# A change to a kernel

A Trainium2 kernel in raw Bass. Each change is traced through the code before it is run; then its result is given, and at the end why.

## The inputs

The reference program's inputs, by name, type and shape:

~~~text
L0_attn_x: float32 [4, 1024, 128]
L0_attn_norm_w: float32 [128]
L0_attn_in_proj_w: float32 [512, 128]
L0_attn_conv_w: float32 [256, 4]
L0_attn_conv_b: float32 [256]
L0_attn_x_proj_w: float32 [48, 256]
L0_attn_dt_proj_w: float32 [256, 16]
L0_attn_dt_proj_b: float32 [256]
L0_attn_A_log: float32 [256, 16]
L0_attn_D: float32 [256]
L0_attn_out_proj_w: float32 [128, 256]
L0_attn_norm_f_w: float32 [128]
L0_ffn_W1: float32 [8, 128, 512]
L0_ffn_b1: float32 [8, 512]
L0_ffn_W2: float32 [8, 512, 128]
L0_ffn_b2: float32 [8, 128]
L0_ffn_gate_W: float32 [128, 8]
L0_ffn_shared_W: float32 [128, 128]
L0_ffn_shared_b: float32 [128]
L0_ffn_gamma: float32 [128]
L0_ffn_beta: float32 [128]
L1_attn_Wq: float32 [16, 128, 8]
L1_attn_bq: float32 [16, 8]
L1_attn_Wk: float32 [16, 128, 8]
L1_attn_bk: float32 [16, 8]
L1_attn_Wv: float32 [16, 128, 8]
L1_attn_bv: float32 [16, 8]
L1_attn_Wo: float32 [128, 128]
L1_attn_bo: float32 [128]
L1_ffn_router_w: float32 [128, 64]
L1_ffn_w1: float32 [64, 128, 128]
L1_ffn_w2: float32 [64, 64, 128]
~~~

## The kernel

This version passes the check below. Parts that the changes do not touch are left out, as marked.

~~~python
from contextlib import ExitStack
import numpy as np
import concourse.bass as bass
from concourse import mybir
F32 = mybir.dt.float32
F32R = mybir.dt.float32r
BF16 = mybir.dt.bfloat16
I32 = mybir.dt.int32
U32 = mybir.dt.uint32
ALU = mybir.AluOpType
ACT = mybir.ActivationFunctionType
AX = mybir.AxisListType
P = 128
T = 4096
BATCH = 4
SEQ = T // BATCH
CH = 512
NCH = T // CH
EPS = 1e-5
LN_EXP = "natural_log_exp_and_others"
# ... lines 21 to 41 left out
        for lo in range(0, rows.shape[0], step):
# ... lines 43 to 45 left out
def mamba_front(nc, io, keep):
    XN, U, DT, G, XT = keep["XN"], keep["U"], keep["DT"], keep["G"], keep["XT"]
    with ExitStack() as ctx:
        sb = lambda n, s, d=F32: ctx.enter_context(nc.sbuf_tensor("a_" + n, s, d))
        sem = lambda n: ctx.enter_context(nc.semaphore(n))
        bank = lambda n: ctx.enter_context(nc.psum_tensor(n, [P, CH], F32))
# ... lines 52 to 56 left out
        L = sb("L", [P, 2, 2, CH])
# ... lines 58 to 69 left out
        eps, one, ident, selw = keep["eps"], keep["one"], keep["ident"], keep["selw"]
# ... lines 71 to 74 left out
        s_w = sem("a_weights")
# ... lines 76 to 98 left out
        s_l = sem("a_ln_dt")
# ... lines 100 to 111 left out
        def _(sp):
            for b in range(BATCH):
                cols = slice(b * SEQ, (b + 1) * SEQ)
# ... lines 115 to 220 left out
        def _(dve):
# ... lines 222 to 228 left out
            def conv(b, h):
# ... lines 230 to 232 left out
                for k in range(TAPS):
                    for c in range(2):
# ... lines 235 to 238 left out
                        else:
                            dve.wait_ge(s_tap, i * (2 * TAPS - 2) + 2 * (k - 1) + c + 1)
                            ins = nc.vector.scalar_tensor_tensor(out=out, in0=src, scalar=conv_w[:, c, k:k + 1],
# ... lines 242 to 321 left out
def mamba_scan(nc, io, keep):
# ... lines 323 to 327 left out
    with ExitStack() as ctx:
        sb = lambda n, s, d=F32: ctx.enter_context(nc.sbuf_tensor("s_" + n, s, d))
        sem = lambda n: ctx.enter_context(nc.semaphore(n))
        bank = lambda n: ctx.enter_context(nc.psum_tensor(n, [P, CH], F32))
        sel = sb("sel", [P, 2 * NST, P], F32R)
        ident, selw = keep["ident"], keep["selw"]
# ... lines 334 to 347 left out
        ps_y = [bank(f"ps_y{c}") for c in range(2)]
        s_w = sem("s_weights")
# ... lines 350 to 365 left out
        s_m, s_mc, s_mi = sem("s_b_spread_early"), sem("s_b_copied"), sem("s_input_by_pool")
# ... lines 367 to 554 left out
def mamba_back(nc, io, keep):
    XN, U, XT, X1 = keep["XN"], keep["U"], keep["XT"], keep["X1"]
    ones, ident, eps = keep["ones"], keep["ident"], keep["eps"]
    with ExitStack() as ctx:
        sb = lambda n, s, d=F32: ctx.enter_context(nc.sbuf_tensor("k_" + n, s, d))
        def sem(n):
            keep["used_too"].append(ctx.enter_context(nc.semaphore("k_" + n)))
            return keep["used_too"][-1]
        banks = lambda n: [ctx.enter_context(nc.psum_tensor(f"k_{n}{k}", [P, CH], F32)) for k in range(2)]
        z_w, out_w, norm_w = keep["back_w"]
        s_w = keep["s_kw"]
# ... lines 566 to 573 left out
        s_z, s_sz, s_g, s_ce, s_o, s_t, s_sq, s_m = (sem(n) for n in (
# ... lines 575 to 589 left out
        def _(act):
# ... lines 591 to 597 left out
            def squares(i, k):
                act.wait_ge(s_t, i + 1)
                if i >= 2:
                    act.wait_ge(s_m, i - 1)
                nc.scalar.activation(SQ[:, k, :], chunk(X1, i), ACT.Square).then_inc(s_sq, 1)
            def inv_rms(i, k):
                act.wait_ge(s_m, i + 1)
# ... lines 605 to 623 left out
        def _(dve):
            nc.vector.tensor_tensor(centre[:], ident[:], ones[:], ALU.subtract).then_inc(s_ce, 1)
# ... lines 626 to 629 left out
            dve.wait_ge(s_w, 48)
# ... lines 631 to 645 left out
        def _(pe):
            pe.wait_ge(s_w, 48)
# ... lines 648 to 661 left out
            def mean_square(i, k):
# ... lines 663 to 665 left out
                nc.tensor.matmul(ps_m[k][:], ones[:], SQ[:, k, :], start=True, stop=True).then_inc(s_m, 1)
# ... lines 667 to 679 left out
        sb = lambda n, s, d=F32: ctx.enter_context(nc.sbuf_tensor("m_" + n, s, d))
# ... lines 681 to 687 left out
NT = T // P
PER = CH // P
E0 = 8
HID = 512
HM = HID // P
BIG = 1e30
GROUPS = ((0, 8), (8, 24), (24, 32))
NGR = len(GROUPS)
GBLK = [2 * (hi - lo) + E0 - 1 for lo, hi in GROUPS]
KMAX = max(hi - lo for lo, hi in GROUPS)
QUADS = [(g, j, min(PER, GBLK[g] - j)) for g in range(NGR) for j in range(0, GBLK[g], PER)]
NQ = len(QUADS)
FIRSTB = [sum(n for _, _, n in QUADS[:q]) for q in range(NQ + 1)]
NBLK = FIRSTB[NQ]
QOF = [q for q in range(NQ) for _ in range(QUADS[q][2])]
GQ = [[q for q in range(NQ) if QUADS[q][0] == g] for g in range(NGR)]
GOF = [next(g for g, (lo, hi) in enumerate(GROUPS) if lo <= t < hi) for t in range(NT)]
# ... lines 705 to 711 stand in the diff
    return ap.unsqueeze(2).broadcast_to([ap.shape[0], ap.shape[1], n])
def row_wide(ap, n):
    return ap.unsqueeze(1).broadcast_to([ap.shape[0], n, ap.shape[1]])
def turns(q, ring):
    return q // ring + 1
def projection_weights(keep):
    flat = keep["over"][:].rearrange("p t e -> p (t e)")
    return [flat[:, j * P:(j + 1) * P] for j in range(3)], flat[:, 3 * P:3 * P + 2], flat[:, 4 * P:5 * P]
def ffn(nc, io, keep):
    X1, X2, X2t, ident = keep["X1"], keep["X2"], keep["X2t"], keep["ident"]
    xs, s_xz = keep["xs"], keep["s_xz"]
    ys = [nc.dram_tensor(f"expert_rows_out{g}", [GBLK[g] * P, P], F32).ap() for g in range(NGR)]
    with ExitStack() as ctx:
        sb = lambda n, s, d=F32: ctx.enter_context(nc.sbuf_tensor("f_" + n, s, d))
        def sem(n):
            keep["used_too"].append(ctx.enter_context(nc.semaphore("f_" + n)))
            return keep["used_too"][-1]
        bank = lambda n: ctx.enter_context(nc.psum_tensor("f_" + n, [P, CH], F32))
        ACC = X2t
        X1t = sb("X1t", [P, NT, P])
        gate_w = sb("gate_w", [P, E0])
        sh_w = sb("sh_w", [P, P])
        sh_b = sb("sh_b", [P, P])
        b2big = sb("b2big", [P, NT // 2, P])
        gamma = sb("gamma", [P, P])
        beta = sb("beta", [P, P])
        L = sb("L", [P, NT, E0])
# ... lines 739 to 745 stand in the diff
        comb = sb("comb", [P, NT, E0])
        combT = sb("combT", [P, 2, P])
# ... lines 748 to 766 stand in the diff
        ended = sb("ended", [1, NBLK, E0])
        eidf = sb("eidf", [1, NBLK])
        eid = sb("eid", [1, NBLK], I32)
# ... lines 770 to 774 left out
        HT = sb("HT", [P, RH, HM, P])
        YB = sb("YB", [P, RY, PER, P])
        YG = sb("YG", [P, RG, 2, P])
        stats = sb("stats", [P, NT, 6])
# ... lines 779 to 784 stand in the diff
        s_w, s_b2, s_z, s_k, s_lg, s_sh, s_tr = (sem(n) for n in (
# ... lines 786 to 793 stand in the diff
        s_ys = [sem(f"rows_stored{r}") for r in range(RY)]
        s_g = keep["s_gathered"]
        s_xt, s_xc, s_h, s_ht, s_y, s_yc = (sem(n) for n in (
            "rows_turned", "rows_copied", "hidden", "hidden_gelu", "expert_out", "out_copied"))
        s_add, s_ln, s_v, s_sq, s_fin, s_x2, s_x2c = (sem(n) for n in (
            "rows_added", "norm", "variance", "root", "x2_token_major", "x2_transposed", "x2_copied"))
# ... lines 800 to 805 stand in the diff
                (gate_w[:], io["gate_w"]), (sh_w[:], io["sh_w"]),
                (sh_b[:], io["sh_b"].rearrange("(a n) -> a n", a=1).broadcast_to([P, P])),
                (gamma[:], io["gamma"].rearrange("(a n) -> a n", a=1).broadcast_to([P, P])),
                (beta[:], io["beta"].rearrange("(a n) -> a n", a=1).broadcast_to([P, P])),
            ):
                sp.dma_start(dst, src).then_inc(s_w, 16)
# ... lines 812 to 814 left out
            for t in range(NT // 2):
                sp.dma_start(b2big[t * E0:(t + 1) * E0, t, :], io["b2"]).then_inc(s_b2, 16)
            def rows_in(q):
                g, j, n = QUADS[q]
                if j == 0:
                    sp.wait_ge(s_sc[g], 16 * 2 * (GROUPS[g][1] - GROUPS[g][0]))
                if q >= RXS:
                    sp.wait_ge(s_xt, q - RXS + 1)
                sp.dma_start(XS[:, q % RXS, 0:n, :], xs[g][j * P:(j + n) * P, :].rearrange("(a p) n -> p a n", p=P)).then_inc(s_xl[q % RXS], 16)
            def weights(k):
# ... lines 825 to 830 stand in the diff
            sp.wait_ge(s_ei, 1)
            for k in range(RW):
# ... lines 833 to 835 left out
            for q in range(NQ):
                for k in range(max(FIRSTB[q], RW), FIRSTB[q + 1]):
# ... lines 838 to 841 left out
            for dst, src in (
                [(w[j], io[n]) for j, n in enumerate(("Wq", "Wk", "Wv"))]
                + [(bias[:, j:j + 1], io[n].rearrange("h (k a) -> (h k) a", a=1)) for j, n in enumerate(("bq", "bk"))]
# ... lines 845 to 848 left out
        def _(pool):
            nc.gpsimd.iota(iota_i[:], pattern=[[0, NT], [1, E0]], base=0, channel_multiplier=0).then_inc(s_k, 1)
            nc.gpsimd.memset(trif[:], 0.0).then_inc(s_k, 1)
# ... lines 852 to 862 stand in the diff
            nc.gpsimd.memset(b2big[:], 0.0).then_inc(s_z, 1)
            pool.wait_ge(s_xz, filled(keep, s_xz))
# ... lines 865 to 871 stand in the diff
                                                in_=X1t[:, t, :], in_offset=None, bounds_check=GBLK[g] * P - 1,
                                                oob_is_err=False).then_inc(s_sc[g], 16)
            def gather(g):
                lo, hi = GROUPS[g]
                for r in range(RY):
                    done = [q for q in range(GQ[g][-1] + 1) if q % RY == r]
                    pool.wait_ge(s_ys[r], 16 * len(done))
                for t in range(lo, hi):
                    if t >= RG:
                        pool.wait_ge(s_add, 2 * PER * ((t - RG) // PER + 1))
                    for r in range(2):
                        pool.indirect_dma_start(out=YG[:, t % RG, r, :], out_offset=None, in_=ys[g],
                                                in_offset=bass.IndirectOffsetOnAxis(ap=idx_s[:, r, t:t + 1].bitcast(U32), axis=0),
                                                bounds_check=GBLK[g] * P - 1, oob_is_err=False).then_inc(s_g[t % RG], 16)
# ... lines 886 to 888 left out
            scatter(2)
            gather(1)
# ... lines 891 to 907 stand in the diff
                if k >= RH:
                    act.wait_ge(s_y, k - RH + 1)
                for m in range(HM):
                    nc.scalar.activation(HT[:, k % RH, m, :], ps_h[k % RH][:, m * P:(m + 1) * P], ACT.Gelu,
                                         bias=b1[:, k % RW, m:m + 1]).then_inc(s_ht, 1)
            def rows_out(q):
                g, j, n = QUADS[q]
# ... lines 915 to 917 left out
            def root(g, nth):
                act.wait_ge(s_v, 2 * g + nth)
                part = rstd[:, GROUPS[g][0]:GROUPS[g][1]]
                nc.scalar.activation(part, part, ACT.Sqrt).then_inc(s_sq, 1)
# ... lines 922 to 932 left out
            for i in range(NCH):
                act.wait_ge(s_x2, i + 1)
                nc.scalar.activation(chunk(X2, i), ps_t[i % 2][:], ACT.Copy).then_inc(s_x2c, 1)
        @block.vector
        def _(dve):
            n = 0
            def link(ins):
                nonlocal n
                n += 1
                ins.then_inc(s_rt, 1)
                dve.wait_ge(s_rt, n)
            def also(ins):
# ... lines 945 to 1019 stand in the diff
                if q >= 2:
                    dve.wait_ge(s_h, FIRSTB[q - 1])
                cols = QUADS[q][2] * P
                nc.vector.tensor_copy(XT[:, q % 2, 0:cols], ps_t[q % 2][:, 0:cols]).then_inc(s_xc, 1)
            def out_copy(q):
                dve.wait_ge(s_y, FIRSTB[q + 1])
                if q >= RY:
                    dve.wait_ge(s_ys[q % RY], 16 * turns(q - RY, RY))
                cols = QUADS[q][2] * P
                nc.vector.tensor_copy(YB[:, q % RY].rearrange("p a n -> p (a n)")[:, 0:cols], ps_y[q % 2][:, 0:cols]).then_inc(s_yc, 1)
# ... lines 1030 to 1039 left out
            def variance(g, done):
                part = slice(*GROUPS[g])
                dve.wait_ge(s_ln, done)
                nc.vector.tensor_scalar(rstd[:, part], mv[:, part, 1], EPS, None, ALU.add).then_inc(s_v, 1)
            def inverse(g, nth):
                part = slice(*GROUPS[g])
                dve.wait_ge(s_sq, 2 * g + nth)
                dve.wait_ge(s_ln, mark(nc.vector.reciprocal(rstd[:, part], rstd[:, part])))
            def combine(i):
                tiles = range(i * PER, (i + 1) * PER)
                g = GOF[i * PER]
                part = slice(i * PER, (i + 1) * PER)
                dve.wait_ge(s_sc[g], 16 * 2 * (GROUPS[g][1] - GROUPS[g][0]))
                mark(nc.vector.tensor_tensor(X1t[:, part, :], X1t[:, part, :], row_wide(beta[:], PER), ALU.add))
                if i == 0:
                    dve.wait_ge(s_a0, NCH)
# ... lines 1056 to 1068 left out
            def residual(g):
                tiles = range(*GROUPS[g])
# ... lines 1071 to 1082 left out
                variance(g, aggregate(tiles, at))
            def normalise(g):
                inverse(g, 2)
                for t in range(*GROUPS[g]):
                    nc.vector.tensor_scalar(ACC[:, t, :], ACC[:, t, :], mv[:, t, 0:1], rstd[:, t:t + 1],
                                            ALU.subtract, ALU.mult).then_inc(s_fin, 1)
            rows_copy(0)
# ... lines 1090 to 1095 stand in the diff
                    variance(0, combine(1))
                elif q == BESIDE + 2:
                    residual(0)
                elif q == BESIDE + 3:
                    normalise(0)
                elif q == NQ - 1:
# ... lines 1102 to 1109 left out
            residual(2)
            normalise(2)
        @block.tensor
# ... lines 1113 to 1148 stand in the diff
                    pe.wait_ge(s_xc, q - 1)
                for a in range(QUADS[q][2]):
                    mm = nc.tensor.transpose(ps_t[q % 2][:, a * P:(a + 1) * P], XS[:, q % RXS, a, :], ident[:])
                mm.then_inc(s_xt, 1)
            def up(k):
                q = QOF[k]
                a = k - FIRSTB[q]
                pe.wait_ge(s_xc, q + 1)
                pe.wait_ge(s_ew[k % RW], 32 * turns(k, RW))
                if k >= RH:
                    pe.wait_ge(s_ht, HM * (k - RH + 1))
                for m in range(HM):
                    mm = nc.tensor.matmul(ps_h[k % RH][:, m * P:(m + 1) * P], w1[:, k % RW, m * P:(m + 1) * P], XT[:, q % 2, a * P:(a + 1) * P],
                                          start=True, stop=True)
                mm.then_inc(s_h, 1)
            def down(k):
                q = QOF[k]
                a = k - FIRSTB[q]
# ... lines 1167 to 1173 stand in the diff
                for m in range(HM):
                    mm = nc.tensor.matmul(ps_y[q % 2][:, a * P:(a + 1) * P], HT[:, k % RH, m, :], w2_e[:, m * P:(m + 1) * P],
                                          start=m == 0, stop=m == HM - 1)
                mm.then_inc(s_y, 1)
            pe.wait_ge(s_ix, 1)
            turn(0)
            expert = {}
            pe.wait_ge(s_ei, 1)
# ... lines 1182 to 1187 stand in the diff
            up_and_turn(0)
            up_and_turn(1)
            for k in range(NBLK):
# ... lines 1191 to 1196 stand in the diff
                if i >= 2:
                    pe.wait_ge(s_x2c, i - 1)
                for t in range(PER):
                    mm = nc.tensor.transpose(ps_t[i % 2][:, t * P:(t + 1) * P], ACC[:, i * PER + t, :], ident[:])
# ... lines 1201 to 1221 left out
RP = 4
# ... lines 1223 to 1225 left out
TOPK = 4
CAP = P
SLOTS = E1 * CAP
# ... lines 1229 to 1239 left out
def attn_project(nc, io, keep, dram):
    X2, Vt, Q, K = keep["X2"], keep["Vt"], keep["Q"], keep["K"]
    with ExitStack() as ctx:
        sb = lambda n, s, d=F32: ctx.enter_context(nc.sbuf_tensor("p_" + n, s, d))
        sem = lambda n: ctx.enter_context(nc.semaphore("p_" + n))
        bank = lambda n: ctx.enter_context(nc.psum_tensor("p_" + n, [P, CH], F32))
# ... lines 1246 to 1252 left out
        s_w = keep["s_pw"]
# ... lines 1254 to 1259 left out
        def _(sp):
# ... lines 1261 to 1268 left out
            for k in range(RQ):
                sp.wait_ge(s_d[k], 16 * 2 * PARTS * NCH // RQ)
# ... lines 1271 to 1284 left out
        def _(act):
            act.wait_ge(s_w, 16 * 6)
# ... lines 1287 to 1306 left out
        def _(dve):
            dve.wait_ge(s_w, 16 * 6)
            def third(i, k):
                for x in range(2):
                    dve.wait_ge(s_p1, i * 2 + x + 1)
                    nc.vector.tensor_tensor(parts[:, i % RQ, x, 2, :], rest[:, k, x, :], parts[:, i % RQ, x, 1, :], ALU.subtract).then_inc(s_p2, 1)
# ... lines 1313 to 1339 left out
GE = 4
NGE = E1 // GE
QTR = NT // BATCH
BEYOND = 1 << 17
IDS, PRB, DST = P, P + TOPK, P + 2 * TOPK
ROW = P + 3 * TOPK
# ... lines 1346 to 1393 left out
def attend_and_route(nc, io, keep, dram, slots):
    Vt, CX, ident, Q, K, s_ld = keep["Vt"], keep["CX"], keep["ident"], keep["Q"], keep["K"], keep["s_ld"]
    X, XM, ex, oh, w2 = keep["X2t"], keep["XM"], keep["over"], keep["oh"], keep["w2"]
    with ExitStack() as ctx:
        sb = lambda n, s, d=F32: ctx.enter_context(nc.sbuf_tensor("t_" + n, s, d))
        sem = lambda n: ctx.enter_context(nc.semaphore("t_" + n))
        bank = lambda n, m=1: ctx.enter_context(nc.psum_tensor("t_" + n, [P, m * CH], F32))
        VG = sb("VG", [P, 2, QT, GH * VW])
        PT = sb("PT", [P, RP, GH, CH])
# ... lines 1403 to 1420 left out
        top = sb("top", [P, QTR, 8])
        idx = sb("idx", [P, QTR, 8], U32)
# ... lines 1423 to 1425 left out
        iota = sb("iota", [P, QTR, E1])
# ... lines 1427 to 1431 left out
        M = sb("M", [P, QTR, E1], BF16)
        tri = sb("tri", [P, P], BF16)
        ones = sb("ones", [P, P], BF16)
        base = sb("base", [P, QTR + 1, E1])
        pos = sb("pos", [P, QTR, E1])
        posj = sb("posj", [P, TOPK, QTR])
        slot = sb("slot", [P, TOPK, QTR])
        past_cap = sb("past_cap", [P, TOPK, QTR])
        idx_s = sb("idx_s", [P, TOPK, NT], I32)
# ... lines 1441 to 1443 left out
        s_m, s_mb = sem("mask_f32"), sem("mask")
# ... lines 1445 to 1447 left out
        s_st, s_exp, s_mk, s_pv, s_vg = (sem(n) for n in ("scores2", "exped", "masked", "context", "v_group"))
        s_ev = sem("context_copied")
        s_dr, s_mq = sem("reciprocal"), sem("max_chain")
        s_zb = keep["s_zb"]
        s_w, s_zw, s_c0, s_bo = (sem(n) for n in ("route_weights", "w2_zeroed", "consts", "bias_added"))
        s_r, s_ln, s_v, s_sq, s_n = (sem(n) for n in ("residual", "norm", "variance", "sqrt", "normed"))
        s_rt, s_if, s_nt, s_e, s_pr, s_rm, s_x, s_sc = (sem(n) for n in (
# ... lines 1455 to 1492 left out
        def _(pool):
# ... lines 1494 to 1541 left out
            for gi in range(TG):
                for n, (c, kt, r) in enumerate(BLOCKS):
# ... lines 1544 to 1550 left out
                    if kt >= c * PER:
                        pool.wait_ge(s_exp, pair_use(gi, n) + 2 + AHEAD)
                        part = PT[:, n % RP, :, 0:P]
# ... lines 1554 to 1572 left out
        def _(act):
# ... lines 1574 to 1581 left out
            def turned(q, k):
                for p in range(2):
                    act.wait_ge(s_st, turn_use(q, k) + p + 1)
                    if k:
                        act.wait_ge(s_p1, route_use(q, "out", p) + 1)
                    elif q:
                        act.wait_ge(s_p1, route_use(q - 1, "logits") + 1)
                    nc.scalar.activation(CXT[:, p, :], ps_s[p][:, 0:CH], ACT.Copy).then_inc(s_exp, 1)
# ... lines 1590 to 1594 left out
            def route_exp(q, lo, hi):
                act.wait_ge(s_e, 2 * unit(q, lo) + 2)
                tiles = slice(q * QTR + lo, q * QTR + hi)
# ... lines 1598 to 1625 left out
        def _(dve):
# ... lines 1627 to 1654 left out
            def divide(gi, c, use):
# ... lines 1656 to 1664 left out
                for t in range(PER):
                    ins = nc.vector.tensor_tensor(out[:, t], src[:, t, :, 0:DK], den[:, c, t].unsqueeze(2).broadcast_to([P, GH, DK]), ALU.mult)
                ins.then_inc(s_mx, 1)
            m = l = 0
            def link(ins):
                nonlocal m
                m += 1
                ins.then_inc(s_rt, 1)
                dve.wait_ge(s_rt, m)
            def also(ins):
                nonlocal m
                m += 1
                ins.then_inc(s_rt, 1)
# ... lines 1678 to 1709 left out
            def choose(q, lo, hi):
                tiles = slice(q * QTR + lo, q * QTR + hi)
                dve.wait_ge(s_mx, route_use(q, "logits", lo // PER) + 1 + BANKS1)
                for t in range(lo, hi):
                    also(nc.vector.max(top[:, t, :], LG[:, t, :]))
                yield
                dve.wait_ge(s_rt, m)
                for t in range(lo, hi):
                    also(nc.vector.max_index(idx[:, t, :], top[:, t, :], LG[:, t, :]))
                    if t == PER - 1:
                        yield
                yield
                dve.wait_ge(s_rt, m)
                nc.vector.tensor_copy(idxf[:, lo:hi], idx[:, lo:hi]).then_inc(s_if, 1)
                nc.vector.tensor_tensor(ex[:, tiles, :], LG[:, lo:hi], wide(top[:, lo:hi, 0], E1), ALU.subtract).then_inc(s_e, 1)
                nc.vector.tensor_tensor(ex4[:, lo:hi], top[:, lo:hi, 0:TOPK], wide(top[:, lo:hi, 0], TOPK), ALU.subtract).then_inc(s_e, 1)
                dve.wait_ge(s_if, unit(q, lo) + 1)
                nc.vector.tensor_copy(XM[:, tiles, IDS:IDS + TOPK], idxf[:, lo:hi, 0:TOPK]).then_inc(s_nt, 1)
                yield
                dve.wait_ge(s_pl, TOPK * q)
                for j in range(TOPK):
                    nc.vector.tensor_tensor(oh[:, j, lo:hi], iota[:, lo:hi], wide(idxf[:, lo:hi, j], E1), ALU.is_equal).then_inc(s_oh, 1)
                    if j % 2:
                        yield
                if q + 1 < BATCH:
                    return
                dve.wait_ge(s_oh, TOPK * (unit(q, lo) + 1))
                if lo == 0:
                    dve.wait_ge(s_ov, q)
                for j in range(2):
                    also(nc.vector.tensor_tensor(pair[:, j, lo:hi], oh[:, 2 * j, lo:hi], oh[:, 2 * j + 1, lo:hi], ALU.add))
                yield
                dve.wait_ge(s_rt, m)
                nc.vector.tensor_tensor(M[:, lo:hi], pair[:, 0, lo:hi], pair[:, 1, lo:hi], ALU.add).then_inc(s_rm, 1)
            def counts(q, use, lo, hi):
# ... lines 1745 to 1747 left out
                for t in range(lo, hi):
                    ins = nc.vector.tensor_tensor(base[:, t + 1, :], base[:, t, :], ps_1[use % BANKS1][:, (t - lo) * E1:(t - lo + 1) * E1], ALU.add)
# ... lines 1750 to 1757 left out
            def place(q, lo, hi):
                tiles = slice(q * QTR + lo, q * QTR + hi)
                dve.wait_ge(s_mx, route_use(q, "rank", 2 * (lo // PER) + 1) + 1 + BANKS1)
                if q + 1 < BATCH:
                    for _ in range(7):
                        yield
                    dve.wait_ge(s_pl, TOPK * (q + 1))
                else:
                    for j in range(TOPK):
                        also(nc.vector.tensor_tensor(oh[:, j, lo:hi], oh[:, j, lo:hi], pos[:, lo:hi], ALU.mult))
                    dve.wait_ge(s_rt, m)
                link(nc.vector.tensor_reduce(posj[:, :, lo:hi], oh[:, :, lo:hi], AX.X, ALU.add))
                yield
                experts = idxf[:, lo:hi, 0:TOPK].rearrange("p t j -> p j t")
                sl, pc = slot[:, :, lo:hi], past_cap[:, :, lo:hi]
                link(nc.vector.tensor_scalar(sl, posj[:, :, lo:hi], float(CAP - 1), None, ALU.min))
                link(nc.vector.scalar_tensor_tensor(out=sl, in0=experts, scalar=float(CAP), in1=sl, op0=ALU.mult, op1=ALU.add))
                link(nc.vector.tensor_scalar(pc, posj[:, :, lo:hi], float(CAP), float(BEYOND), ALU.is_ge, ALU.mult))
                link(nc.vector.tensor_tensor(pc, pc, sl, ALU.add))
                nc.vector.tensor_copy(idx_s[:, :, tiles], pc).then_inc(s_x, 1)
                yield
                dve.wait_ge(s_pr, 2 * unit(q, lo) + 2)
                link(nc.vector.tensor_reduce(total[:, lo:hi], ex[:, tiles, :], AX.X, ALU.add))
                link(nc.vector.reciprocal(total[:, lo:hi], total[:, lo:hi]))
                nc.vector.tensor_tensor(XM[:, tiles, PRB:PRB + TOPK], ex4[:, lo:hi], wide(total[:, lo:hi], TOPK), ALU.mult).then_inc(s_nt, 1)
                yield
                link(nc.vector.tensor_tensor(ex[:, tiles, :], ex[:, tiles, :], wide(total[:, lo:hi], E1), ALU.mult))
                link(nc.vector.scalar_tensor_tensor(out=beyond[:, lo:hi], in0=pos[:, lo:hi], scalar=float(CAP), in1=M[:, lo:hi], op0=ALU.is_ge, op1=ALU.mult))
                yield
                nc.vector.tensor_tensor(ex[:, tiles, :], ex[:, tiles, :], beyond[:, lo:hi], ALU.mult).then_inc(s_ov, 1)
# ... lines 1788 to 1929 left out
            def logits(q, use, lo, hi):
                pe.wait_ge(s_exp, turn_use(q, 1) + (hi - 1) // PER + 1 + AHEAD)
                pe.wait_ge(s_mx, use + 1)
                for t in range(lo, hi):
                    mm = nc.tensor.matmul(ps_1[use % BANKS1][:, (t - lo) * E1:(t - lo + 1) * E1], CXT[:, t // PER, t % PER * P:(t % PER + 1) * P], router[:],
                                          start=True, stop=True)
                mm.then_inc(s_p1, 1)
# ... lines 1937 to 1989 left out
def attention(nc, io, keep, slots):
# ... lines 1991 to 1995 left out
    QK = keep["QK"]
    with ExitStack() as ctx:
        sb = lambda n, s, d=F32: ctx.enter_context(nc.sbuf_tensor("c_" + n, s, d))
        own = dict(keep, Vt=sb("Vt", [P, NT, P]), Q=[QK[:, 2 * g] for g in range(NG)], K=[QK[:, 2 * g + 1] for g in range(NG)],
                   s_ld=[ctx.enter_context(nc.semaphore(f"heads_loaded{g}")) for g in range(NG)])
        attn_project(nc, io, own, dram)
        attend_and_route(nc, io, own, dram, slots)
def moe_experts(nc, io, keep, slots, out4, last_rows):
    ident, w1, w2, over, overT = keep["ident"], keep["w1"], keep["w2"], keep["over"], keep["overT"]
    RX = 4
    with ExitStack() as ctx:
        sb = lambda n, s, d=F32: ctx.enter_context(nc.sbuf_tensor("e_" + n, s, d))
        sem = lambda n: ctx.enter_context(nc.semaphore("e_" + n))
        bank = lambda n: ctx.enter_context(nc.psum_tensor("e_" + n, [P, CH], F32))
        x = sb("x", [P, RX, GE, ROW])
        xT = sb("xT", [P, 2, CH])
        S = sb("S", [P, 2, GE, I1])
# ... lines 2013 to 2019 left out
        mine = sb("mine", [P, RX, GE, 2, TOPK])
# ... lines 2021 to 2023 left out
        ps_h = [bank(f"ps_h{k}") for k in range(2)]
        ps_t = [bank(f"ps_t{k}") for k in range(2)]
        ps_y = [bank(f"ps_y{k}") for k in range(2)]
# ... lines 2027 to 2031 left out
        s_id, s_q, s_nt, s_l, s_ot, s_oc = (sem(n) for n in (
            "ids", "note_chain", "noted", "last_row", "over_turned", "over_copied"))
# ... lines 2034 to 2193 left out
    X, XM, ident, overT = keep["X2t"], keep["XM"], keep["ident"], keep["overT"]
    NP = NT // PER
    with ExitStack() as ctx:
        sb = lambda n, s, d=F32: ctx.enter_context(nc.sbuf_tensor("y_" + n, s, d))
        sem = lambda n: ctx.enter_context(nc.semaphore("y_" + n))
# ... lines 2199 to 2267 left out
def attend_and_moe(nc, io, keep, out):
    slots = keep["slots"]
    last_rows = nc.dram_tensor("last_slot_outputs", [E1, P], F32).ap()
    with ExitStack() as ctx:
        QK = ctx.enter_context(nc.sbuf_tensor("heads", [P, 2 * NG, GH, SEQ], BF16))
        flat = lambda lo, hi: QK[:, lo:hi].rearrange("p a j t -> p (a j t)").bitcast(F32)
# ... lines 2274 to 2284 left out
        sb = lambda n, s, d=F32: ctx.enter_context(nc.sbuf_tensor(n, s, d))
# ... lines 2286 to 2294 left out
        keep["slots"] = nc.dram_tensor("slots", [SLOTS, ROW], F32).ap()
# ... lines 2296 to 2314 left out
        gate_w=gated("gate_W"), sh_w=gated("shared_W"), sh_b=gated("shared_b"), gamma=gated("gamma"), beta=gated("beta"),
# ... lines 2316 to 2330 left out
~~~

## The check

Each version is built for the chip and then run in the instruction-level simulator with its race detector on. The run must end, and the outputs must be finite and agree with the reference within bounds. A version can fail by a data race, a semaphore race, a deadlock, NaN or inf, wrong values, a read of memory that it has not written, or a refusal by the build. The simulator fills memory that was never written with NaN and refuses most reads of bytes that still belong to an earlier tile.

## Change 1, to the kernel above

~~~diff
--- before.py
+++ after.py
@@ -705,7 +705,8 @@
 RW = 6
 RXS = 3
 RY = 3
-RH = 4
+RH = 3
+PARTS_OF = ((0, 1), (1, NGR))
 RG = 16
 BESIDE = GQ[1][4]
 def wide(ap, n):
@@ -739,7 +740,6 @@
         iota_i = sb("iota_i", [P, NT, E0], I32)
         iota = sb("iota", [P, NT, E0])
         oh = sb("oh", [P, 2, NT, E0])
-        eq = sb("eq", [P, NT, E0])
         top = sb("top", [P, 2, NT])
         idx = sb("idx", [P, 2, NT])
         wt = sb("wt", [P, 3, NT])
@@ -748,19 +748,22 @@
         trif = sb("trif", [P, P])
         tri = sb("tri", [P, P], BF16)
         onesb = sb("onesb", [P, P], BF16)
-        M = sb("M", [P, E0 * NT], BF16)
-        reset = sb("reset", [P, E0, NT])
+        sizes = [GROUPS[hi - 1][1] - GROUPS[lo][0] for lo, hi in PARTS_OF]
+        by_part = lambda n, shape, d=F32: [sb(f"{n}{p}", shape(nt), d) for p, nt in enumerate(sizes)]
+        eq = by_part("eq", lambda nt: [P, nt, E0])
+        M = by_part("M", lambda nt: [P, E0 * nt], BF16)
+        reset = by_part("reset", lambda nt: [P, E0, nt])
         reset_e = sb("reset_e", [P, NGR, E0])
-        seen = sb("seen", [P, E0, NT])
-        pos = sb("pos", [P, E0, NT])
+        seen = by_part("seen", lambda nt: [P, E0, nt])
+        pos = by_part("pos", lambda nt: [P, E0, nt])
         steps_i = sb("steps_i", [P, KMAX], I32)
         steps = sb("steps", [P, KMAX])
         more = sb("more", [P, NGR, E0, KMAX])
         nblk = sb("nblk", [P, NGR * E0])
         ends = sb("ends", [P, NGR * E0])
         begins = sb("begins", [P, NGR * E0])
-        prod = sb("prod", [P, 2, NT, E0])
-        slot = sb("slot", [P, 2, NT])
+        prod = by_part("prod", lambda nt: [P, 2, nt, E0])
+        slot = by_part("slot", lambda nt: [P, 2, nt])
         idx_s = sb("idx_s", [P, 2, NT], I32)
         blk_i = sb("blk_i", [1, max(GBLK)], I32)
         blk = sb("blk", [1, max(GBLK)])
@@ -779,6 +782,7 @@
         mv = sb("mv", [P, NT, 2])
         rstd = sb("rstd", [P, NT])
         ps_h = [bank(f"ps_h{m}") for m in range(RH)]
+        ps_r = bank("ps_r")
         ps_y = [bank(f"ps_y{k}") for k in range(2)]
         ps_t = [bank(f"ps_t{k}") for k in range(2)]
         s_w2 = sem("w2_loaded")
@@ -786,8 +790,8 @@
             "weights", "b2_loaded", "b2_zeroed", "constants", "logits", "shared", "x_turned"))
         s_l, s_gelu, s_x1t, s_rt, s_d, s_exp, s_m, s_rk = (sem(n) for n in (
             "logits_copied", "shared_gelu", "x_token_major", "route", "difference", "gate_exp", "mask", "ranks"))
-        s_ix, s_ei, s_cb, s_ct, s_ctc, s_b2m, s_shb, s_a0 = (sem(n) for n in (
-            "slots", "block_experts", "comb", "comb_t", "comb_t_copied", "b2_sum", "shared_bias", "acc_begun"))
+        s_ix, s_ei, s_cb, s_ct, s_ctc, s_b2m, s_a0 = (sem(n) for n in (
+            "slots", "block_experts", "comb", "comb_t", "comb_t_copied", "b2_sum", "acc_begun"))
         s_sc = keep["s_dispatched"]
         s_xl = [sem(f"rows_loaded{r}") for r in range(RXS)]
         s_ew = [sem(f"expert_weights{r}") for r in range(RW)]
@@ -800,6 +804,7 @@
         ctx.enter_context(nc.allow_non_contiguous_dma(reason="small per-feature vectors"))
         block = ctx.enter_context(nc.Block())
         view = lambda a: a[:].rearrange("p e t -> p t e")
+        part_of = lambda k: 0 if QUADS[QOF[k]][0] < PARTS_OF[0][1] else 1
         @block.sync
         def _(sp):
             for dst, src in (
@@ -825,6 +830,8 @@
                 if k >= RW:
                     sp.wait_ge(s_y, k - RW + 1)
                 r = k % RW
+                if k == FIRSTB[GQ[1][0]]:
+                    sp.wait_ge(s_ei, 2)
                 one_e = bass.ds(sp.value_load(eid[0:1, k:k + 1], min_val=0, max_val=E0 - 1), 1)
                 sp.dma_start(w1[:, r, :], io["W1"][one_e].rearrange("a p n -> p (a n)")).then_inc(s_ew[r], 16)
                 sp.dma_start(b1[:, r, :], io["b1T"][one_e].rearrange("a p m -> p (a m)")).then_inc(s_ew[r], 16)
@@ -852,11 +859,14 @@
             pool.wait_ge(s_k, 2)
             nc.gpsimd.affine_select(out=trif[:], in_=trif[:], compare_op=ALU.is_gt, fill=-1.0, base=0,
                                     pattern=[[1, P]], channel_multiplier=-1).then_inc(s_k, 1)
-            nc.gpsimd.memset(reset[:], 1.0).then_inc(s_k, 1)
+            for p in range(2):
+                nc.gpsimd.memset(reset[p][:], 1.0).then_inc(s_k, 1)
             nc.gpsimd.memset(reset_e[:], 1.0).then_inc(s_k, 1)
-            pool.wait_ge(s_k, 5)
-            for lo, hi in GROUPS:
-                nc.gpsimd.memset(reset[:, :, lo:lo + 1], 0.0).then_inc(s_k, 1)
+            pool.wait_ge(s_k, 6)
+            for p, (a, z) in enumerate(PARTS_OF):
+                for lo, hi in GROUPS[a:z]:
+                    lo -= GROUPS[a][0]
+                    nc.gpsimd.memset(reset[p][:, :, lo:lo + 1], 0.0).then_inc(s_k, 1)
             nc.gpsimd.memset(reset_e[:, :, 0:1], 0.0).then_inc(s_k, 1)
             nc.gpsimd.iota(steps_i[:], pattern=[[P, KMAX]], base=0, channel_multiplier=0).then_inc(s_k, 1)
             nc.gpsimd.iota(blk_i[:], pattern=[[1, max(GBLK)]], base=0, channel_multiplier=0).then_inc(s_k, 1)
@@ -865,7 +875,7 @@
             def scatter(g):
                 lo, hi = GROUPS[g]
                 pool.wait_ge(s_x1t, -(-hi // PER))
-                pool.wait_ge(s_ix, 1)
+                pool.wait_ge(s_ix, 1 if g < PARTS_OF[0][1] else 2)
                 for t in range(lo, hi):
                     for r in range(2):
                         pool.indirect_dma_start(out=xs[g], out_offset=bass.IndirectOffsetOnAxis(ap=idx_s[:, r, t:t + 1].bitcast(U32), axis=0),
@@ -891,17 +901,21 @@
             gather(2)
         @block.scalar
         def _(act):
-            nc.scalar.preload_act_table_set(LN_EXP)
-            for i in range(NCH):
+            nc.scalar.preload_act_table(ACT.Gelu)
+            def row_major(i):
                 act.wait_ge(s_tr, i + 1)
                 nc.scalar.activation(X1t[:, i * PER:(i + 1) * PER, :].rearrange("p t n -> p (t n)"), ps_t[i % 2][:], ACT.Copy).then_inc(s_x1t, 1)
+            for i in range(4):
+                row_major(i)
+            for i in range(NCH):
+                act.wait_ge(s_sh, i + 1)
+                nc.scalar.activation(ACC[:, i * PER:(i + 1) * PER, :].rearrange("p t n -> p (t n)"), ps_y[i % 2][:], ACT.Gelu).then_inc(s_gelu, 1)
+                if i + 4 < NCH:
+                    row_major(i + 4)
+            nc.scalar.preload_act_table_set(LN_EXP)
             act.wait_ge(s_d, 1)
             nc.scalar.activation(wt[:, 2, :], wt[:, 0, :], ACT.Exp).then_inc(s_exp, 1)
             nc.scalar.preload_act_table(ACT.Gelu)
-            for i in range(NCH):
-                act.wait_ge(s_shb, i + 1)
-                part = ACC[:, i * PER:(i + 1) * PER, :].rearrange("p t n -> p (t n)")
-                nc.scalar.activation(part, part, ACT.Gelu).then_inc(s_gelu, 1)
             def hidden(k):
                 act.wait_ge(s_h, k + 1)
                 act.wait_ge(s_ew[k % RW], 32 * turns(k, RW))
@@ -945,75 +959,88 @@
                 nonlocal n
                 n += 1
                 ins.then_inc(s_rt, 1)
-            dve.wait_ge(s_k, 8 + NGR)
+            dve.wait_ge(s_k, 9 + NGR)
             also(nc.vector.tensor_copy(iota[:], iota_i[:]))
             also(nc.vector.tensor_copy(tri[:], trif[:]))
             also(nc.vector.memset(onesb[:], 1.0))
             also(nc.vector.tensor_copy(steps[:], steps_i[:]))
             also(nc.vector.tensor_copy(blk[:], blk_i[:]))
-            dve.wait_ge(s_lg, 1)
-            nc.vector.tensor_copy(L[:].rearrange("p t e -> p (t e)"), ps_h[0][:, 0:NT * E0]).then_inc(s_l, 1)
-            dve.wait_ge(s_l, 1)
-            dve.wait_ge(s_rt, n)
-            for r in range(2):
-                link(nc.vector.tensor_reduce(top[:, r, :], L[:], AX.X, ALU.max))
-                link(nc.vector.tensor_tensor(eq[:], L[:], wide(top[:, r, :], E0), ALU.is_equal))
-                link(nc.vector.scalar_tensor_tensor(out=eq[:], in0=eq[:], scalar=-float(E0), in1=iota[:], op0=ALU.mult, op1=ALU.add))
-                link(nc.vector.tensor_reduce(idx[:, r, :], eq[:], AX.X, ALU.min))
-                link(nc.vector.tensor_scalar(idx[:, r, :], idx[:, r, :], float(E0), None, ALU.add))
-                link(nc.vector.tensor_tensor(oh[:, r], iota[:], wide(idx[:, r, :], E0), ALU.is_equal))
-                if r == 0:
-                    link(nc.vector.scalar_tensor_tensor(out=L[:], in0=oh[:, 0], scalar=-BIG, in1=L[:], op0=ALU.mult, op1=ALU.add))
-            nc.vector.tensor_tensor(M[:].rearrange("p (e t) -> p t e", t=NT), oh[:, 0], oh[:, 1], ALU.add).then_inc(s_m, 1)
+            flat = lambda a: a[:].rearrange("p e t -> p (e t)")
+            def choose(p):
+                lo, hi = GROUPS[PARTS_OF[p][0]][0], GROUPS[PARTS_OF[p][1] - 1][1]
+                tiles = slice(lo, hi)
+                dve.wait_ge(s_lg, p + 1)
+                nc.vector.tensor_copy(L[:, tiles, :].rearrange("p t e -> p (t e)"), ps_r[:, lo * E0:hi * E0]).then_inc(s_l, 1)
+                dve.wait_ge(s_l, p + 1)
+                dve.wait_ge(s_rt, n)
+                for r in range(2):
+                    link(nc.vector.tensor_reduce(top[:, r, tiles], L[:, tiles, :], AX.X, ALU.max))
+                    link(nc.vector.tensor_tensor(eq[p][:], L[:, tiles, :], wide(top[:, r, tiles], E0), ALU.is_equal))
+                    link(nc.vector.scalar_tensor_tensor(out=eq[p][:], in0=eq[p][:], scalar=-float(E0), in1=iota[:, tiles, :], op0=ALU.mult, op1=ALU.add))
+                    link(nc.vector.tensor_reduce(idx[:, r, tiles], eq[p][:], AX.X, ALU.min))
+                    link(nc.vector.tensor_scalar(idx[:, r, tiles], idx[:, r, tiles], float(E0), None, ALU.add))
+                    link(nc.vector.tensor_tensor(oh[:, r, tiles, :], iota[:, tiles, :], wide(idx[:, r, tiles], E0), ALU.is_equal))
+                    if r == 0:
+                        link(nc.vector.scalar_tensor_tensor(out=L[:, tiles, :], in0=oh[:, 0, tiles, :], scalar=-BIG, in1=L[:, tiles, :],
+                                                            op0=ALU.mult, op1=ALU.add))
+                nc.vector.tensor_tensor(M[p][:].rearrange("p (e t) -> p t e", t=hi - lo), oh[:, 0, tiles, :], oh[:, 1, tiles, :], ALU.add).then_inc(s_m, 1)
+            def place(p):
+                a, z = PARTS_OF[p]
+                first_tile, nt = GROUPS[a][0], sizes[p]
+                cols = E0 * nt
+                counts, below = ps_r[:, CH - 2 * cols:CH - cols], ps_r[:, CH - cols:CH]
+                mine = slice(a * E0, z * E0)
+                dve.wait_ge(s_rk, 2 * p + 2)
+                link(nc.vector.tensor_tensor_scan(flat(seen[p]), flat(reset[p]), counts, 0.0, ALU.mult, ALU.add))
+                also(nc.vector.tensor_tensor(flat(pos[p]), flat(seen[p]), below, ALU.add))
+                for g in range(a, z):
+                    also(nc.vector.tensor_tensor(more[:, g], wide(seen[p][:, :, GROUPS[g][1] - first_tile - 1], KMAX), row_wide(steps[:], E0), ALU.is_gt))
+                dve.wait_ge(s_rt, n)
+                link(nc.vector.tensor_reduce(nblk[:, mine], more[:, a:z].rearrange("p g e k -> p (g e) k"), AX.X, ALU.add))
+                link(nc.vector.tensor_tensor_scan(ends[:, mine], reset_e[:, a:z].rearrange("p g e -> p (g e)"), nblk[:, mine], 0.0, ALU.mult, ALU.add))
+                link(nc.vector.tensor_tensor(begins[:, mine], ends[:, mine], nblk[:, mine], ALU.subtract))
+                for g in range(a, z):
+                    lo, hi = (t - first_tile for t in GROUPS[g])
+                    also(nc.vector.scalar_tensor_tensor(out=pos[p][:, :, lo:hi], in0=wide(begins[:, g * E0:(g + 1) * E0], hi - lo), scalar=float(P),
+                                                        in1=pos[p][:, :, lo:hi], op0=ALU.mult, op1=ALU.add))
+                dve.wait_ge(s_rt, n)
+                tiles = slice(first_tile, first_tile + nt)
+                for r in range(2):
+                    also(nc.vector.tensor_tensor(prod[p][:, r], oh[:, r, tiles, :], view(pos[p]), ALU.mult))
+                dve.wait_ge(s_rt, n)
+                link(nc.vector.tensor_reduce(slot[p][:].rearrange("p r t -> p (r t)"), prod[p][:].rearrange("p r t e -> p (r t) e"), AX.X, ALU.add))
+                nc.vector.tensor_copy(idx_s[:, :, tiles], slot[p][:]).then_inc(s_ix, 1)
+                first = begin = sum(GBLK[:a])
+                for g in range(a, z):
+                    also(nc.vector.tensor_tensor(ended[:, first:first + GBLK[g], :], row_wide(ends[0:1, g * E0:(g + 1) * E0], GBLK[g]),
+                                                 wide(blk[:, 0:GBLK[g]], E0), ALU.is_le))
+                    first += GBLK[g]
+                dve.wait_ge(s_rt, n)
+                link(nc.vector.tensor_reduce(eidf[:, begin:first], ended[:, begin:first, :], AX.X, ALU.add))
+                nc.vector.tensor_scalar(eid[:, begin:first], eidf[:, begin:first], float(E0 - 1), None, ALU.min).then_inc(s_ei, 1)
+            choose(0)
+            place(0)
+            choose(1)
             nc.vector.tensor_tensor(wt[:, 0, :], top[:, 1, :], top[:, 0, :], ALU.subtract).then_inc(s_d, 1)
-            dve.wait_ge(s_rk, 2)
-            flat = lambda a: a[:].rearrange("p e t -> p (e t)")
-            link(nc.vector.tensor_tensor_scan(flat(seen), flat(reset), ps_h[2][:, 0:E0 * NT], 0.0, ALU.mult, ALU.add))
-            also(nc.vector.tensor_tensor(flat(pos), flat(seen), ps_h[1][:, 0:E0 * NT], ALU.add))
-            for g, (lo, hi) in enumerate(GROUPS):
-                also(nc.vector.tensor_tensor(more[:, g], wide(seen[:, :, hi - 1], KMAX), row_wide(steps[:], E0), ALU.is_gt))
-            dve.wait_ge(s_rt, n)
-            link(nc.vector.tensor_reduce(nblk[:], more[:].rearrange("p g e k -> p (g e) k"), AX.X, ALU.add))
-            link(nc.vector.tensor_tensor_scan(ends[:], reset_e[:].rearrange("p g e -> p (g e)"), nblk[:], 0.0, ALU.mult, ALU.add))
-            link(nc.vector.tensor_tensor(begins[:], ends[:], nblk[:], ALU.subtract))
-            for g, (lo, hi) in enumerate(GROUPS):
-                also(nc.vector.scalar_tensor_tensor(out=pos[:, :, lo:hi], in0=wide(begins[:, g * E0:(g + 1) * E0], hi - lo), scalar=float(P),
-                                                    in1=pos[:, :, lo:hi], op0=ALU.mult, op1=ALU.add))
-            dve.wait_ge(s_rt, n)
-            for r in range(2):
-                also(nc.vector.tensor_tensor(prod[:, r], oh[:, r], view(pos), ALU.mult))
-            dve.wait_ge(s_rt, n)
-            link(nc.vector.tensor_reduce(slot[:].rearrange("p r t -> p (r t)"), prod[:].rearrange("p r t e -> p (r t) e"), AX.X, ALU.add))
-            nc.vector.tensor_copy(idx_s[:], slot[:]).then_inc(s_ix, 1)
-            first = 0
-            for g in range(NGR):
-                also(nc.vector.tensor_tensor(ended[:, first:first + GBLK[g], :], row_wide(ends[0:1, g * E0:(g + 1) * E0], GBLK[g]),
-                                             wide(blk[:, 0:GBLK[g]], E0), ALU.is_le))
-                first += GBLK[g]
-            dve.wait_ge(s_rt, n)
-            link(nc.vector.tensor_reduce(eidf[:], ended[:], AX.X, ALU.add))
-            nc.vector.tensor_scalar(eid[:], eidf[:], float(E0 - 1), None, ALU.min).then_inc(s_ei, 1)
-            dve.wait_ge(s_exp, 1)
-            link(nc.vector.tensor_scalar(wt[:, 0, :], wt[:, 2, :], 1.0, None, ALU.add))
-            link(nc.vector.reciprocal(wt[:, 1, :], wt[:, 0, :]))
-            link(nc.vector.tensor_tensor(wt[:, 2, :], wt[:, 2, :], wt[:, 1, :], ALU.mult))
-            for r in range(2):
-                also(nc.vector.tensor_tensor(oh[:, r], oh[:, r], wide(wt[:, 1 + r, :], E0), ALU.mult))
-            dve.wait_ge(s_rt, n)
-            nc.vector.tensor_tensor(comb[:], oh[:, 0], oh[:, 1], ALU.add).then_inc(s_cb, 1)
-            dve.wait_ge(s_w, 16 * 5)
-            for i in range(NCH):
-                dve.wait_ge(s_sh, i + 1)
-                nc.vector.tensor_tensor(ACC[:, i * PER:(i + 1) * PER, :], ps_y[i % 2][:].rearrange("p (t n) -> p t n", n=P),
-                                        row_wide(sh_b[:], PER), ALU.add).then_inc(s_shb, 1)
-            for h in range(2):
-                dve.wait_ge(s_ct, h + 1)
-                nc.vector.tensor_copy(combT[:, h, :], ps_t[h][:, 0:P]).then_inc(s_ctc, 1)
-            for i in range(NCH):
+            place(1)
+            def shares():
+                dve.wait_ge(s_exp, 1)
+                link(nc.vector.tensor_scalar(wt[:, 0, :], wt[:, 2, :], 1.0, None, ALU.add))
+                link(nc.vector.reciprocal(wt[:, 1, :], wt[:, 0, :]))
+                link(nc.vector.tensor_tensor(wt[:, 2, :], wt[:, 2, :], wt[:, 1, :], ALU.mult))
+                for r in range(2):
+                    also(nc.vector.tensor_tensor(oh[:, r], oh[:, r], wide(wt[:, 1 + r, :], E0), ALU.mult))
+                dve.wait_ge(s_rt, n)
+                nc.vector.tensor_tensor(comb[:], oh[:, 0], oh[:, 1], ALU.add).then_inc(s_cb, 1)
+            def turned_shares():
+                for h in range(2):
+                    dve.wait_ge(s_ct, h + 1)
+                    nc.vector.tensor_copy(combT[:, h, :], ps_r[:, h * P:(h + 1) * P]).then_inc(s_ctc, 1)
+            def biases(i):
                 dve.wait_ge(s_b2m, i + 1)
                 dve.wait_ge(s_gelu, i + 1)
                 part = ACC[:, i * PER:(i + 1) * PER, :].rearrange("p t n -> p (t n)")
-                nc.vector.scalar_tensor_tensor(out=part, in0=part, scalar=0.5, in1=ps_y[i % 2][:], op0=ALU.mult, op1=ALU.add).then_inc(s_a0, 1)
+                nc.vector.scalar_tensor_tensor(out=part, in0=part, scalar=0.5, in1=ps_r[:], op0=ALU.mult, op1=ALU.add).then_inc(s_a0, 1)
             m = 0
             def rows_copy(q):
                 dve.wait_ge(s_xt, q + 1)
@@ -1090,6 +1117,13 @@
             for q in range(NQ):
                 if q + 1 < NQ:
                     rows_copy(q + 1)
+                if q == 0:
+                    shares()
+                elif q == 1:
+                    turned_shares()
+                elif q < 2 + NCH // 2:
+                    biases(2 * q - 4)
+                    biases(2 * q - 3)
                 if q == BESIDE:
                     combine(0)
                 elif q == BESIDE + 1:
@@ -1113,36 +1147,53 @@
         def _(pe):
             pe.wait_ge(s_w, 16 * 5)
             tile = lambda t: X1[:, t * P:(t + 1) * P]
-            for t in range(NT):
-                mm = nc.tensor.matmul(ps_h[0][:, t * E0:(t + 1) * E0], tile(t), gate_w[:], start=True, stop=True)
-            mm.then_inc(s_lg, 1)
-            for i in range(NCH):
+            def logits(lo, hi):
+                for t in range(lo, hi):
+                    mm = nc.tensor.matmul(ps_r[:, t * E0:(t + 1) * E0], tile(t), gate_w[:], start=True, stop=True)
+                mm.then_inc(s_lg, 1)
+            def turned(i):
                 if i >= 2:
                     pe.wait_ge(s_x1t, i - 1)
                 for t in range(PER):
                     mm = nc.tensor.transpose(ps_t[i % 2][:, t * P:(t + 1) * P], tile(i * PER + t), ident[:])
                 mm.then_inc(s_tr, 1)
-            pe.wait_ge(s_m, 1)
-            nc.tensor.matmul(ps_h[2][:, 0:E0 * NT], onesb[:], M[:], start=True, stop=True).then_inc(s_rk, 1)
-            nc.tensor.matmul(ps_h[1][:, 0:E0 * NT], tri[:], M[:], start=True, stop=True).then_inc(s_rk, 1)
+            def shared(i):
+                if i >= 2:
+                    pe.wait_ge(s_gelu, i - 1)
+                for t in range(PER):
+                    out = ps_y[i % 2][:, t * P:(t + 1) * P]
+                    nc.tensor.matmul(out, tile(i * PER + t), sh_w[:], start=True, stop=False)
+                    mm = nc.tensor.matmul(out, ident[:], sh_b[:], start=False, stop=True)
+                mm.then_inc(s_sh, 1)
+            def ranks(p):
+                cols = E0 * sizes[p]
+                pe.wait_ge(s_m, p + 1)
+                nc.tensor.matmul(ps_r[:, CH - 2 * cols:CH - cols], onesb[:], M[p][:], start=True, stop=True).then_inc(s_rk, 1)
+                nc.tensor.matmul(ps_r[:, CH - cols:CH], tri[:], M[p][:], start=True, stop=True).then_inc(s_rk, 1)
+            logits(0, sizes[0])
+            for i in range(2):
+                turned(i)
+            pe.wait_ge(s_l, 1)
+            logits(sizes[0], NT)
+            ranks(0)
+            for i in range(2, 4):
+                turned(i)
             for i in range(NCH):
-                if i >= 2:
-                    pe.wait_ge(s_shb, i - 1)
-                for t in range(PER):
-                    mm = nc.tensor.matmul(ps_y[i % 2][:, t * P:(t + 1) * P], tile(i * PER + t), sh_w[:], start=True, stop=True)
-                mm.then_inc(s_sh, 1)
-            pe.wait_ge(s_cb, 1)
-            pe.wait_ge(s_x1t, NCH)
-            for h in range(2):
-                nc.tensor.transpose(ps_t[h][:, 0:P], comb[:, h * 16:(h + 1) * 16, :].rearrange("p t e -> p (t e)"), ident[:]).then_inc(s_ct, 1)
-            pe.wait_ge(s_b2, 16 * NT // 2)
-            pe.wait_ge(s_ctc, 2)
-            for i in range(NCH):
-                pe.wait_ge(s_shb, min(i + 7, NCH))
-                if i >= 2:
-                    pe.wait_ge(s_a0, i - 1)
+                shared(i)
+                if i + 4 < NCH:
+                    turned(i + 4)
+            ranks(1)
+            def comb_turned():
+                pe.wait_ge(s_cb, 1)
+                for h in range(2):
+                    nc.tensor.transpose(ps_r[:, h * P:(h + 1) * P], comb[:, h * 16:(h + 1) * 16, :].rearrange("p t e -> p (t e)"), ident[:]).then_inc(s_ct, 1)
+            def b2_sum(i):
+                pe.wait_ge(s_b2, 16 * NT // 2)
+                pe.wait_ge(s_ctc, 2)
+                if i:
+                    pe.wait_ge(s_a0, i)
                 cols = b2big[:, (i % 4) * PER:(i % 4 + 1) * PER, :].rearrange("p t n -> p (t n)")
-                nc.tensor.matmul(ps_y[i % 2][:], combT[:, i // 4, :], cols, start=True, stop=True).then_inc(s_b2m, 1)
+                nc.tensor.matmul(ps_r[:], combT[:, i // 4, :], cols, start=True, stop=True).then_inc(s_b2m, 1)
             def turn(q):
                 pe.wait_ge(s_xl[q % RXS], 16 * turns(q, RXS))
                 if q >= 2:
@@ -1167,7 +1218,7 @@
                 pe.wait_ge(s_ht, HM * (k + 1))
                 if a == 0:
                     if q < 2:
-                        pe.wait_ge(s_a0, NCH)
+                        pe.wait_ge(s_gelu, NCH)
                     else:
                         pe.wait_ge(s_yc, q - 1)
                 w2_e = w2[:, bass.ds(expert[k], 1), :].rearrange("p a n -> p (a n)")
@@ -1182,6 +1233,8 @@
             pe.wait_ge(s_w2, 16 * E0)
             def up_and_turn(k):
                 up(k)
+                if k == FIRSTB[GQ[1][0]]:
+                    pe.wait_ge(s_ei, 2)
                 expert[k] = pe.value_load(eid[0:1, k:k + 1], min_val=0, max_val=E0 - 1)
                 if k == FIRSTB[QOF[k]] and QOF[k] + 1 < NQ:
                     turn(QOF[k] + 1)
@@ -1191,6 +1244,11 @@
                 if k + 2 < NBLK:
                     up_and_turn(k + 2)
                 down(k)
+                q, nth = QOF[k], k - FIRSTB[QOF[k]]
+                if q == 1 and nth == 0:
+                    comb_turned()
+                elif 2 <= q < 2 + NCH // 2 and nth < 2:
+                    b2_sum(2 * q - 4 + nth)
             pe.wait_ge(s_xc, NQ)
             for i in range(NCH):
                 pe.wait_ge(s_fin, (i + 1) * PER)
~~~

### Trace

1. Hunks in order.
 - RH goes 4→3, and PARTS_OF is added.
 - `eq, M, reset, seen, pos, prod, slot` become lists of two tensors with tile counts 8 and 24.
 - Bank `ps_r` is added; `s_shb` and the wait `dve.wait_ge(s_w, 16 * 5)` go.
 - The `weights` queue gains `sp.wait_ge(s_ei, 2)`; `s_k` counts shift; `scatter` waits on `s_ix` 1 or 2.
 - ScalarE takes Gelu straight from `ps_y` into ACC, interleaved with `row_major`.
 - VectorE runs choose(0), place(0), choose(1), place(1); shares, turned_shares and biases move into the q loop.
 - TensorE is split into logits, turned, shared and ranks; comb_turned and b2_sum follow `down`.

2. Space. PSUM holds 3 (`ps_h`) + 1 (`ps_r`) + 2 + 2 = 8 banks, as 4 + 2 + 2 did. The split tensors keep their element totals (8 + 24 = 32), and HT loses one slot, so SBUF does not grow.

3. Constants. Pool increments `s_k`: iota 1, trif 2, affine_select 3, two resets 5, `reset_e` 6, and `pool.wait_ge(s_k, 6)` matches. Then come three column memsets to 9, `reset_e` 10, `steps_i` 11, `blk_i` 12. VectorE waits 9 + NGR = 12. Reset columns: part 0 lo=0; part 1 lo=0 and 16, which are the starts of groups 1 and 2 relative to tile 8. Every other byte keeps 1.0.

4. Columns of `ps_r`. Logits of part 0 fill 0:64 and of part 1 fill 64:256. Ranks of part 0 (cols=64) are counts 384:448 and below 448:512. Part 1 (cols=192) has counts 128:320 and below 320:512, overlapping part 1's logits. Are those logits read first? `ranks(1)` waits `s_m` 2, and M[1] comes after the copy to L was waited through `s_l` 2. It also comes after place(0), whose reads of counts and below are closed by `dve.wait_ge(s_rt, n)`. So the overwrite is safe.

5. Bank collisions on `ps_r` between TensorE and VectorE. logits(8,32) waits `s_l` 1, after the only read in choose(0). ranks(0) waits `s_m` 1; place(0) waits `s_rk` 2 and then reads, while TensorE works on `ps_t` and `ps_y`. choose(1) reads after `s_lg` 2 and, by VectorE order, after `s_rk` 2, with no TensorE write possible before `s_m` 2. place(1) waits `s_rk` 4. The next write is comb_turned, behind `s_cb` 1, which VectorE raises after place(1). No pair overlaps.

6. Accumulation in `shared`. For each t: start=True to columns t*128, then start=False to the same columns, immediately. The next t's start clears bits of the whole bank, but the earlier columns already hold finished sums, and the Trainium skill (PSUM) says only bits are cleared, not data. `ident.T @ sh_b` gives `sh_b`'s rows, each the bias since it was broadcast to [P, P]. So Gelu sees x·W + b as before, and `biases` still applies 0.5.

7. Start-up interleave of TensorE and ScalarE. ScalarE does row_major 0..3, then for each i gelu(i) and row_major(i+4). TensorE: turned 0, 1; ranks(0); turned(2) waits `s_x1t` 1; turned(3) waits 2. i=0: shared(0), turned(4) waits `s_x1t` 3. i=2: shared(2) waits `s_gelu` 1, turned(6) waits `s_x1t` 5, which row_major(4) after gelu(0) supplies. i=3: turned(7) waits 6, supplied after gelu(1). i=7: shared(7) waits `s_gelu` 6. Neither queue needs the other's later entry, so this runs through. VectorE needs only `s_lg` and `s_rk`, and TensorE needs `s_l` and `s_m`: choose(0) → ranks(0) → place(0) → choose(1) → ranks(1), with no cycle.

8. The removed `pe.wait_ge(s_x1t, NCH)`: can turn(0) write `ps_t[0]` while row_major(6) still reads it? turn(0)'s own waits reach only `s_x1t` 2 through scatter(0). But shared(7) earlier on TensorE waited `s_gelu` 6, so gelu(5) had completed; ScalarE issued row_major(6) after gelu(2) and row_major(7) after gelu(3), both before gelu(5). The skill's PSUM page calls ScalarE's queue strict FIFO, so both reads are behind that semaphore.

9. The removed VectorE wait on `s_w`: `beta` is still read in combine. VectorE waits `s_lg` 1, and that matmul followed `pe.wait_ge(s_w, 16 * 5)`, all five loads. The order is carried transitively. `sh_b` is now read by TensorE behind the same wait.

10. VectorE chains. In place(0): a=0, z=1, `mine`=0:8, begin=0, first=23, so `eid` 0:23. In place(1): `mine`=8:24, begin=23, GBLK 39+23, giving 23:85 = NBLK. `more` uses column hi-first_tile-1: 7; then 15 and 23. pos slices are 0:8; 0:16 and 16:24. scan, nblk, ends, begins and slot are linked; the `also` groups touch disjoint bytes and are waited. `oh` is rewritten in shares only after place(1) consumed it. Each scan or add reads at most one PSUM operand.

11. Readers of `eid` and `idx_s`. FIRSTB[6]=23, so the queue issuing weights and TensorE both wait `s_ei` 2 at k=23, and later k follow in queue order. Part 1's writes are at 23 and above, disjoint from early loads. scatter(1) and scatter(2) wait `s_ix` 2.

12. Main loop. VectorE q=0: rows_copy(1), shares waiting `s_exp`; ScalarE's Exp waits `s_d`, set before place(1). TensorE after down(4): comb_turned waits `s_cb` 1. VectorE q=1: rows_copy(2) waits `s_xt` 3, issued at up_and_turn(4) in trip k=2, before down(4); turned_shares waits `s_ct` 2. q=2: down(8) then b2_sum(0) waits `s_ctc` 2; trip k=9 does up(11), needing `s_xc` 3, already given at q=1; b2_sum(1) waits `s_a0` 1 from biases(0). biases(1) then waits `s_b2m` 2. up(12), in trip k=10, needs `s_xc` 4, and rows_copy(3) precedes biases at q=2. Last: q=5 does b2_sum 6 and 7; that quad has 3 blocks, so nth 0 and 1 both exist. Sums 0..7 and biases 0..7 match, and combine at BESIDE=10 waits `s_a0` 8. Each b2_sum(i) waits `s_a0` i, protecting `ps_r`.

13. RH=3. up(k+2) waits `s_ht` for hidden(k-1), which needs `s_y` k-3, i.e. down(k-4), long issued. No deadlock. `down` for q<2 waits `s_gelu` 8, after which no Gelu reads `ps_y`. The placement of `rows_out` on ScalarE is left out; its dependence on out_copy is not altered by the printed lines.

14. Tables. Gelu is preloaded before the early Gelus, LN_EXP before Exp, Gelu again before hidden; Copy is in every set by the skill's ScalarE page. Values hold.

15. Weighing. No fault was met. The riskiest new access is turn(0) into `ps_t[0]` without the `s_x1t` wait, closed by `pe.wait_ge(s_gelu, i - 1)` in shared(7); next is `ps_r`'s reuse, closed by `s_m`, `s_cb` and `s_a0`. The forecast is a pass, with residual doubt over left-out lines.

Verdict before the run: it passes the check (chance of passing: 87 in 100).

### Result

The version failed with a data race.

~~~text
PsumBankConflict: PSUM bank conflict (core 0): DVE READ(f_ps_r) and the earlier PE WRITE(f_ps_r) both use PSUM bank 3, partitions 0-31, and nothing orders them: the earlier instruction is PE instruction #852 and engine DVE is only synchronized with PE instructions through #851.
Prior Instruction I-8485 :  PE Matmult out=[dt.float32@f_ps_r_set+128:[[512, 128], [1, 128]]] in=[dt.float32@ident_set:[[128, 128], [1, 128]], dt.float32@f_comb_set+128:[[256, 128], [1, 128]]] start_tensor_calc=True stop_tensor_calc=True is_transpose=True tile_size=(128, 128) tile_position=(0, 0)  update:S[f_comb_t]++1
Current Instruction I-7354 : DVE TensorCopy wait:S[f_comb_t]>=1 out=[dt.float32@f_combT_set:[[256, 128], [1, 128]]] in=[dt.float32@f_ps_r_set:[[512, 128], [1, 128]]]  update:S[f_comb_t_copied]++1
~~~

## Trying a fix

The message names bank 3 of `ps_r`, partitions 0-31: VectorE's TensorCopy waits `f_comb_t` >= 1 and reads from offset 0, while the earlier transpose, PE instruction #852, writes from offset 128. VectorE is synchronized only through #851, the h=0 transpose. So the copy is h=0 of `turned_shares`, and the write is h=1 of `comb_turned`. The columns differ, but the bank is one, and TensorE issues h=1 with no wait after h=0. Before the change the halves stood in `ps_t[0]` and `ps_t[1]`, where `dve.wait_ge(s_ct, h + 1)` sufficed; moving both into `ps_r` set it off. A repair can hold the first copy until both transposes have completed. Raising the wait does that and keeps `ps_t` free for `turn`. The other printed reads of `ps_r` wait for the last write of their phase.

~~~diff
--- before.py
+++ after.py
@@ -1035,5 +1035,5 @@
             def turned_shares():
                 for h in range(2):
-                    dve.wait_ge(s_ct, h + 1)
+                    dve.wait_ge(s_ct, 2)
                     nc.vector.tensor_copy(combT[:, h, :], ps_r[:, h * P:(h + 1) * P]).then_inc(s_ctc, 1)
             def biases(i):
~~~

Both transposes raise `s_ct` without waiting for a copy, so a wait for 2 is reachable and adds no cycle. It orders both copies after #852. The next write, `b2_sum(0)`, waits `s_ctc` 2, and each later sum waits for `s_a0`, which closes the remaining reuse of `ps_r`. No count or space changes. The remaining risk is a second fault further into the main loop that this stop hid, or one resting on left-out lines. Chance of passing: 88 in 100.

The patched version passed the check.

The pass confirms that the wait for both transposes closes the reported conflict and that the later waits in the loop are reached; the patched version was not run on a chip. The patch cures the fault. It gives up only the first copy's overlap with the second transpose, which was the fault itself. Having the h=1 transpose wait for `s_ctc` 1 would be another place to mend; no run tested it.

## Why change 1 failed

The deciding rule is on the Trainium skill's PSUM page: two engines on one bank × quadrant at the same time collide, disjoint columns included. Before the change, separate banks protected the copy at h=0.

A chip would be exposed too: the page reports `PSUM_COLLISION`, status 1004, and wrong data in colliding reads. Whether the two would overlap on a given execute was not tested.

The trace in hindsight. Step 5 went wrong: it took up `ps_r` collisions and stopped at "The next write is comb_turned, behind `s_cb` 1 ... No pair overlaps." That orders the first transpose after earlier reads; it does not order the copy at h=0 after the second transpose. Step 12 then passed "turned_shares waits `s_ct` 2" although the code says `h + 1`, which is 1 on the first trip. Writing out both trips beside `ps_r[:, h * P:(h + 1) * P]` and the removed `ps_t[h][:, 0:P]` would have shown a wait sized for two banks now guarding one.

Step 15 repeated the error by naming `s_cb` among the closers of `ps_r`'s reuse.

To carry over. When outputs that had a PSUM bank each are packed into one bank, recheck every per-output wait: a read of the first part must wait for the last TensorE write issued to that bank and quadrant, not only for its own columns, unless that later write is itself ordered after the read, by its own wait or through a chain of waits.
